# Transposing the second normalised rows from their SBUF tile instead of from a DRAM round trip, with the matching reordering, waits and buffer removal

A Trainium2 kernel in raw Bass, reviewed for correctness before it was run.

## The reference

~~~python
import numpy as np
import jax
import jax.numpy as jnp
def _softmax(x, axis=-1):
    return jax.nn.softmax(x, axis=axis)
def _gelu(x):
    return jax.nn.gelu(x, approximate=True)
def _silu(x):
    return jax.nn.silu(x)
def _sigmoid(x):
    return jax.nn.sigmoid(x)
def _layernorm(x, axis=-1, eps=1e-05):
    m = jnp.mean(x, axis=axis, keepdims=True)
    v = jnp.var(x, axis=axis, keepdims=True)
    return (x - m) / jnp.sqrt(v + eps)
def _scatter_add(tgt, idx, src, axis=0):
    return tgt.at[idx].add(src)
def _segment_sum(src, seg, n):
    return jax.ops.segment_sum(src, seg, n)
kernel_name = 'mk_flamingo_gated_d1_seqx_r8_5a0d71'
def setup_inputs(seed: int=0):
    np.random.seed(seed)
    _w = jnp.asarray
    def _rec_inputs():
        import jax
        import jax.numpy as jnp
        _rk = jax.random.key(seed)
        x = 7.22e-05 + 1 * jax.random.normal(jax.random.fold_in(_rk, 1), (32, 64, 512), jnp.float32)
        _lenS = 64 - jax.random.randint(jax.random.fold_in(_rk, 7), (32,), 0, max(1, 64 // 4) + 1, jnp.int32)
        _lenS2 = 64 - jax.random.randint(jax.random.fold_in(_rk, 8), (32,), 0, max(1, 64 // 4) + 1, jnp.int32)
        _ctx_4096P = jax.random.normal(jax.random.fold_in(_rk, 11), (32, 16, 512), jnp.float32)
        _ctx_4096c = jax.random.dirichlet(jax.random.fold_in(_rk, 511), 0.3 * jnp.ones((16,), jnp.float32), (32, 64))
        _ctx_4096t = jnp.einsum('bsk,bkd->bsd', _ctx_4096c, _ctx_4096P)
        _ctx_4096t = _ctx_4096t * jax.lax.rsqrt(jnp.mean(jnp.square(_ctx_4096t)) + 1e-12) * 0.953939
        ctx_4096 = 4.13588e-05 + 0.999923 * (_ctx_4096t + 0.3 * jax.random.normal(jax.random.fold_in(_rk, 611), (32, 64, 512), jnp.float32))
        _g = jax.random.normal(jax.random.fold_in(_rk, 9001), (2, 1), jnp.float32)
        _g = jnp.sign(_g) * jnp.maximum(jnp.abs(_g), 1.0) + (_g == 0) * 1.0
        g_xattn = _g[0]
        g_ffn = _g[1]
        return (x, ctx_4096, g_xattn, g_ffn)
    x, ctx_4096, g_xattn, g_ffn = _rec_inputs()
    def _L0_xattn_setup():
        import jax, jax.numpy as jnp
        import numpy as np
        HEADS = 8
        WINDOW = 16
        def _pointwise(W, b, t):
            return jnp.einsum('oc,bct->bot', W, t) + b[None, :, None]
        key = jax.random.key(seed)
        ks = jax.random.split(key, 10)
        B, C, T = (4, 64, 512)
        s = 0.02
        return {'x': jax.random.normal(ks[0], (B, C, T), jnp.float32), 'cond': jax.random.normal(ks[1], (B, C, T), jnp.float32), 'Wq': jax.random.normal(ks[2], (C, C), jnp.float32) * s, 'bq': jnp.zeros((C,), jnp.float32), 'Wk': jax.random.normal(ks[3], (C, C), jnp.float32) * s, 'bk': jnp.zeros((C,), jnp.float32), 'Wv': jax.random.normal(ks[4], (C, C), jnp.float32) * s, 'bv': jnp.zeros((C,), jnp.float32), 'Wo': jax.random.normal(ks[5], (C, C), jnp.float32) * s, 'bo': jnp.zeros((C,), jnp.float32)}
    _L0_xattn_all = _L0_xattn_setup()
    _L0_xattn_in = {k: v for k, v in _L0_xattn_all.items() if k in ('Wq', 'bq', 'Wk', 'bk', 'Wv', 'bv', 'Wo', 'bo')}
    del _L0_xattn_all
    def _L0_ffn_setup():
        import jax, jax.numpy as jnp
        import numpy as np
        N_STREAMS = 4
        DIM = 128
        SINKHORN_ITERS = 50
        SINKHORN_TAU = 0.1
        RMS_EPS = 1.1920929e-07
        def sinkhorn_log(logits, num_iters=SINKHORN_ITERS, tau=SINKHORN_TAU):
            Z = logits / tau
            u0 = jnp.zeros(Z.shape[:-1], Z.dtype)
            v0 = jnp.zeros_like(u0)
            def step(carry, _):
                u, v = carry
                u = -jax.nn.logsumexp(Z + v[..., None, :], axis=-1)
                v = -jax.nn.logsumexp(Z + u[..., :, None], axis=-2)
                return ((u, v), None)
            (u, v), _ = jax.lax.scan(step, (u0, v0), None, length=num_iters)
            return jnp.exp(Z + u[..., :, None] + v[..., None, :])
        key = jax.random.key(seed)
        ks = jax.random.split(key, 6)
        B, T = (4, 256)
        n, C = (N_STREAMS, DIM)
        wd = n * C
        x = jax.random.normal(ks[0], (B, T, wd), dtype=jnp.float32)
        W_res = 0.01 * jax.random.normal(ks[1], (n * n, wd), dtype=jnp.float32)
        W_pre = 0.01 * jax.random.normal(ks[2], (n, wd), dtype=jnp.float32)
        W_post = 0.01 * jax.random.normal(ks[3], (n, wd), dtype=jnp.float32)
        H_res_base = jnp.full((n, n), -0.5, dtype=jnp.float32)
        H_res_base = H_res_base.at[jnp.arange(n), jnp.arange(n)].set(0.0)
        H_pre_base = jnp.zeros((n,), dtype=jnp.float32).at[0].set(1.0)
        H_post_base = jnp.zeros((n,), dtype=jnp.float32)
        gate = jnp.array([5.0], dtype=jnp.float32)
        W_branch = 1.0 / np.sqrt(C) * jax.random.normal(ks[4], (C, C), dtype=jnp.float32)
        return {'x': x, 'W_res': W_res, 'W_pre': W_pre, 'W_post': W_post, 'H_res_base': H_res_base, 'H_pre_base': H_pre_base, 'H_post_base': H_post_base, 'gate': gate, 'W_branch': W_branch}
    _L0_ffn_all = _L0_ffn_setup()
    _L0_ffn_in = {k: v for k, v in _L0_ffn_all.items() if k in ('W_res', 'W_pre', 'W_post', 'H_res_base', 'H_pre_base', 'H_post_base', 'gate', 'W_branch')}
    del _L0_ffn_all
    return {'x': x, 'ctx_4096': ctx_4096, 'g_xattn': g_xattn, 'g_ffn': g_ffn, 'L0_xattn_Wq': _L0_xattn_in['Wq'], 'L0_xattn_bq': _L0_xattn_in['bq'], 'L0_xattn_Wk': _L0_xattn_in['Wk'], 'L0_xattn_bk': _L0_xattn_in['bk'], 'L0_xattn_Wv': _L0_xattn_in['Wv'], 'L0_xattn_bv': _L0_xattn_in['bv'], 'L0_xattn_Wo': _L0_xattn_in['Wo'], 'L0_xattn_bo': _L0_xattn_in['bo'], 'L0_ffn_W_res': _L0_ffn_in['W_res'], 'L0_ffn_W_pre': _L0_ffn_in['W_pre'], 'L0_ffn_W_post': _L0_ffn_in['W_post'], 'L0_ffn_H_res_base': _L0_ffn_in['H_res_base'], 'L0_ffn_H_pre_base': _L0_ffn_in['H_pre_base'], 'L0_ffn_H_post_base': _L0_ffn_in['H_post_base'], 'L0_ffn_gate': _L0_ffn_in['gate'], 'L0_ffn_W_branch': _L0_ffn_in['W_branch']}
def reference(x, ctx_4096, g_xattn, g_ffn, L0_xattn_Wq, L0_xattn_bq, L0_xattn_Wk, L0_xattn_bk, L0_xattn_Wv, L0_xattn_bv, L0_xattn_Wo, L0_xattn_bo, L0_ffn_W_res, L0_ffn_W_pre, L0_ffn_W_post, L0_ffn_H_res_base, L0_ffn_H_pre_base, L0_ffn_H_post_base, L0_ffn_gate, L0_ffn_W_branch):
    import jax
    import jax.numpy as jnp
    def _L0_xattn_ref(x, cond, Wq, bq, Wk, bk, Wv, bv, Wo, bo):
        import jax, jax.numpy as jnp
        import numpy as np
        HEADS = 8
        WINDOW = 16
        def _pointwise(W, b, t):
            return jnp.einsum('oc,bct->bot', W, t) + b[None, :, None]
        B, C, T = x.shape
        H, W = (HEADS, WINDOW)
        hd = C // H
        scale = hd ** (-0.5)
        pad_left = W // 2
        pad_right = W - pad_left - 1
        q = _pointwise(Wq, bq, x)
        k = _pointwise(Wk, bk, cond)
        v = _pointwise(Wv, bv, cond)
        k = jnp.pad(k, ((0, 0), (0, 0), (pad_left, pad_right)))
        v = jnp.pad(v, ((0, 0), (0, 0), (pad_left, pad_right)))
        idx = jnp.arange(T)[:, None] + jnp.arange(W)[None, :]
        k_win = k[:, :, idx].reshape(B, H, hd, T, W)
        v_win = v[:, :, idx].reshape(B, H, hd, T, W)
        qh = q.reshape(B, H, hd, T)
        dots = jnp.einsum('bhdt,bhdtw->bhtw', qh, k_win) * scale
        attn = jax.nn.softmax(dots, axis=-1)
        out = jnp.einsum('bhtw,bhdtw->bhdt', attn, v_win)
        out = out.reshape(B, C, T)
        return _pointwise(Wo, bo, out)
    def _L0_ffn_ref(x, W_res, W_pre, W_post, H_res_base, H_pre_base, H_post_base, gate, W_branch):
        import jax, jax.numpy as jnp
        import numpy as np
        N_STREAMS = 4
        DIM = 128
        SINKHORN_ITERS = 50
        SINKHORN_TAU = 0.1
        RMS_EPS = 1.1920929e-07
        def sinkhorn_log(logits, num_iters=SINKHORN_ITERS, tau=SINKHORN_TAU):
            Z = logits / tau
            u0 = jnp.zeros(Z.shape[:-1], Z.dtype)
            v0 = jnp.zeros_like(u0)
            def step(carry, _):
                u, v = carry
                u = -jax.nn.logsumexp(Z + v[..., None, :], axis=-1)
                v = -jax.nn.logsumexp(Z + u[..., :, None], axis=-2)
                return ((u, v), None)
            (u, v), _ = jax.lax.scan(step, (u0, v0), None, length=num_iters)
            return jnp.exp(Z + u[..., :, None] + v[..., None, :])
        B, T, nC = x.shape
        n = N_STREAMS
        C = nC // n
        x_norm = x * jax.lax.rsqrt(jnp.mean(x * x, axis=-1, keepdims=True) + RMS_EPS)
        H_res_logits = (x_norm @ W_res.T).reshape(B, T, n, n) + H_res_base
        H_pre_logits = x_norm @ W_pre.T + H_pre_base
        H_post_logits = x_norm @ W_post.T + H_post_base
        H_res = sinkhorn_log(H_res_logits)
        H_pre = jax.nn.softmax(H_pre_logits, axis=-1)
        H_post = jax.nn.softmax(H_post_logits, axis=-1)
        g = jax.nn.sigmoid(gate)[0]
        I = jnp.eye(n, dtype=H_res.dtype)
        H_res = (1.0 - g) * I + g * H_res
        x_streams = x.reshape(B, T, n, C)
        x_pre = jnp.einsum('btnc,btn->btc', x_streams, H_pre)
        y = x_pre @ W_branch
        x_mixed = jnp.einsum('btij,btjc->btic', H_res, x_streams)
        y_distributed = jnp.einsum('btc,btn->btnc', y, H_post)
        return (x_mixed + y_distributed).reshape(B, T, nC)
    x = x + jnp.tanh(g_xattn[0]) * _L0_xattn_ref(_layernorm(x, axis=-1), ctx_4096, L0_xattn_Wq, L0_xattn_bq, L0_xattn_Wk, L0_xattn_bk, L0_xattn_Wv, L0_xattn_bv, L0_xattn_Wo, L0_xattn_bo)
    x = x + jnp.tanh(g_ffn[0]) * _L0_ffn_ref(_layernorm(x, axis=-1), L0_ffn_W_res, L0_ffn_W_pre, L0_ffn_W_post, L0_ffn_H_res_base, L0_ffn_H_pre_base, L0_ffn_H_post_base, L0_ffn_gate, L0_ffn_W_branch)
    return x
_drawn_inputs = setup_inputs
def setup_inputs(seed=0):
    import zlib
    import numpy as np
    out = dict(_drawn_inputs(seed))
    spreads = {'L0_xattn_bq': (0.0, 0.8),
     'L0_xattn_bk': (0.0, 2.0),
     'L0_xattn_bv': (0.0, 0.642),
     'L0_xattn_bo': (0.0, 0.1),
     'L0_ffn_H_post_base': (0.0, 0.335)}
    factors = {'ctx_4096': 8.0, 'L0_xattn_Wq': 8.0, 'L0_xattn_Wk': 8.0, 'L0_xattn_Wv': 8.0}
    for name, (base, spread) in spreads.items():
        noise = np.random.default_rng([zlib.crc32(name.encode()), seed]).standard_normal(out[name].shape)
        drawn = base * np.exp(spread * noise) if base else spread * noise
        out[name] = jnp.asarray(drawn.astype(out[name].dtype))
    for name, factor in factors.items():
        out[name] = (out[name] * factor).astype(out[name].dtype)
    return out
~~~

## The kernel before

This version passed the check below.

Parts that the change does not touch are left out, as marked.

~~~python
from contextlib import ExitStack
import numpy as np
import concourse.bass as bass
from concourse import mybir
F32 = mybir.dt.float32
BF16 = mybir.dt.bfloat16
ALU = mybir.AluOpType
ACT = mybir.ActivationFunctionType
AX = mybir.AxisListType
P = 128
B, C, T = 32, 64, 512
HEADS, WINDOW = 8, 16
HD = C // HEADS
SCALE = float(HD) ** -0.5
PAD = WINDOW // 2
U, V = 4, 4
TB = 32
NTB = T // TB
KW = 48
NBLK = NTB + 1
TP = NBLK * TB
VW = TB + 1
PAIRS = B // 2
GT = 4
NG = NTB // GT
GROUPS = PAIRS * NG
NS, DIM = 4, 128
NTOK = B * C
TILES = NTOK * NS // P
QT = P // TB
NLOG = NS * NS + 2 * NS
NG1 = NS + 1
ITERS = 50
TAU = 0.1
LN_EPS = 1e-5
RMS_EPS = 1.1920929e-07
NEG = -1e30
LIFT = 2.0 ** 100
LN_LIFT = 100 * float(np.log(2.0))
C_BQ, C_BK, C_BV, C_BO, C_GX, C_GF, C_GATE, C_BASE = 0, 1, 2, 3, 4, 5, 6, 7
NSMALL = C_BASE + NLOG
K_ID, K_MASK, K_TOK, K_HEAD = 0, P, P + KW, 2 * P + KW
NCONST = K_HEAD + V
NPICK = NS * P + 2 * (NS - 1)
HALVES = 2 * (ITERS - 1)
STREAMS = 3
UNROLL = 7
assert (ITERS - 1) % UNROLL == 0
class Step:
    def __init__(self, i, c, per=2):
        self.i, self.c, self.per, self.fixed = i, c, per, isinstance(i, int)
    def at(self, off):
        return Step(self.i, self.c + off, self.per)
    def exists(self):
        return not self.fixed or 0 <= self.p < PAIRS
    @property
    def p(self):
# ... lines 58 to 61 left out
    @property
    def uses(self):
        return self.i * (self.per // 2) + (self.c // 2 + 1)
class Group:
# ... lines 66 to 77 left out
def build(nc, x, ctxin, small, consts, pick_rows, w4, wl, wb, out, xn_dram):
    with ExitStack() as ctx:
        def sb(name, shape, dt=F32):
            return ctx.enter_context(nc.sbuf_tensor(name, shape, dt))
        def pb(name, shape):
            return ctx.enter_context(nc.psum_tensor(name, shape, F32))
        def sem(name):
            return ctx.enter_context(nc.semaphore(name))
        def sem2(name):
            return [sem(f"{name}{b}") for b in range(2)]
        small_sb = sb("small_sb", [P, NSMALL])
# ... lines 89 to 91 left out
        wl_sb = sb("wl_sb", [P, NS, NLOG])
        wb_sb = sb("wb_sb", [P, DIM])
        ident = consts_sb[:, K_ID:K_ID + P]
        head_mask = consts_sb[:, K_HEAD:K_HEAD + V]
        ident_bf = sb("ident_bf", [P, P], BF16)
# ... lines 97 to 101 left out
        x_res = [sb(f"x_res{b}", [P, T]) for b in range(2)]
        xn = [sb(f"xn{b}", [P, T]) for b in range(2)]
        v_sb = [sb(f"v_sb{b}", [P, TP]) for b in range(2)]
        q_bd = [sb(f"q_bd{b}", [P, NTB, U, TB]) for b in range(2)]
        k_bd = [sb(f"k_bd{b}", [P, V, TP]) for b in range(2)]
        v_t = [sb(f"v_t{b}", [P, NBLK, VW]) for b in range(2)]
        v_bd = [sb(f"v_bd{b}", [P, U, NBLK, VW]) for b in range(2)]
        stats1 = sb("stats1", [P, 6])
        mv1 = [sb(f"mv1_{b}", [P, 2]) for b in range(2)]
        ln1 = [sb(f"ln1_{b}", [P, 4]) for b in range(2)]
        negmax = [sb(f"negmax{b}", [P, GT * V]) for b in range(2)]
        prob = [sb(f"prob{b}", [P, GT * V, 2 * TB]) for b in range(2)]
        prob_t = [sb(f"prob_t{b}", [P, 2, GT, P]) for b in range(2)]
        den = [sb(f"den{b}", [P, GT, U]) for b in range(2)]
        rden = [sb(f"rden{b}", [P, GT, U]) for b in range(2)]
        o_t = [sb(f"o_t{b}", [P, NTB * U, HD]) for b in range(2)]
        o_c = [sb(f"o_c{b}", [P, T]) for b in range(2)]
        x2 = [sb(f"x2_{b}", [P, T]) for b in range(2)]
        stats2 = sb("stats2", [P, 6])
        mv2 = [sb(f"mv2_{b}", [P, 2]) for b in range(2)]
        ln2 = [sb(f"ln2_{b}", [P, 4]) for b in range(2)]
        xn2 = [sb(f"xn2_{b}", [P, T]) for b in range(2)]
        mv_all = sb("mv_all", [P, PAIRS, 2])
        xr = [sb(f"xr{b}", [P, QT, DIM]) for b in range(2)]
        xr_all = sb("xr_all", [P, PAIRS, QT * DIM])
        xr_t = [sb(f"xr_t{b}", [P, QT * P]) for b in range(2)]
        z_all = sb("z_all", [P, PAIRS, QT * DIM])
        logit = sb("logit", [P, PAIRS, NLOG])
        s_ps = [pb(f"s_ps{b}", [P, 2, 512]) for b in range(2)]
        o_ps = pb("o_ps", [P, GT, 256])
        l_ps = o_ps[:, 0, U * VW:U * VW + NLOG]
        a_ps = pb("a_ps", [P, 512])
        b_ps = pb("b_ps", [P, 512])
        NZERO = 13
        small_ld, w_ld, const_ld, wf_ld = (sem(s) for s in ("small_ld", "w_ld", "const_ld", "wf_ld"))
        zeroed, cleared, const_rdy, gain_rdy, settled = (
            sem(s) for s in ("zeroed", "cleared", "const_rdy", "gain_rdy", "settled"))
        act_g, vec_g = sem("act_g"), sem("vec_g")
        x_ld, c_ld, r_ld, xr_ld = sem2("x_ld"), sem2("c_ld"), sem2("r_ld"), sem2("xr_ld")
        vx, xn_st = sem2("vx"), sem2("xn_st")
        st1_raw, st1, ln1_a, y1, nw1, xn_rdy = (sem(s) for s in ("st1_raw", "st1", "ln1_a", "y1", "nw1", "xn_rdy"))
        q_mm, k_mm, v_mm, q_ev, k_ev, v_ev, vt = (sem(s) for s in ("q_mm", "k_mm", "v_mm", "q_ev", "k_ev", "v_ev", "vt"))
        sc, mx, sub, ex, tr, pv, dn, rd, ov, nrm = (
            sem(s) for s in ("sc", "mx", "sub", "ex", "tr", "pv", "dn", "rd", "ov", "nrm"))
        oc, wo, xres, x2_rdy = sem("oc"), sem("wo"), sem("xres"), sem("x2_rdy")
        st2_raw, st2, mvc, ln2_a, y2, nw2, xn2_rdy = (
            sem(s) for s in ("st2_raw", "st2", "mvc", "ln2_a", "y2", "nw2", "xn2_rdy"))
        xt_mm, xt_ev, l_mm, l_ev, z_mm, z_ev = (sem(s) for s in ("xt_mm", "xt_ev", "l_mm", "l_ev", "z_mm", "z_ev"))
        def settle(eng):
            eng.sem_inc(settled, 1)
        def run_pairs(eng, program, after_first=lambda: None):
            program(Step(-1, 0))
            after_first()
            program(Step(-1, 1))
            for i in (0, 1):
                for c in range(2):
                    program(Step(i, c))
            with eng.Fori(2, PAIRS // 2 - 1) as i:
                for c in range(2):
                    program(Step(i, c))
            for i in (PAIRS // 2 - 1, PAIRS // 2):
                for c in range(2):
# ... lines 164 to 169 left out
        xn_pair = xn_dram.rearrange("(q r) n -> q r n", r=P)
        xn_tile = xn_dram.rearrange("(q t r) (j n) -> q (r j) t n", t=QT, r=TB, j=NS)
        def pick(ap, s):
            return ap[bass.ds(s.p, 1)].rearrange("a r n -> (a r) n")
        def pick_tile(ap, s):
            return ap[bass.ds(s.p, 1)].rearrange("a r t n -> (a r) t n")
        hbd = [sb(f"hbd{b}", [P, QT, TB, NS]) for b in range(2)]
        gbd = [sb(f"gbd{b}", [P, QT, TB, NS]) for b in range(2)]
        h_tok = sb("h_tok", [P, PAIRS, NS, NS])
        g_tok = sb("g_tok", [P, PAIRS, NS, NG1])
        h_row = sb("h_row", [P, QT, PAIRS, NS])
        g_row = sb("g_row", [P, QT, PAIRS, NG1])
        tok = sb("tok", [P, 8, PAIRS])
        gates = sb("gates", [P, PAIRS, 2, NS])
# ... lines 184 to 193 left out
        g_rdy, gz_mm, gz_ev, y_rdy = sem("g_rdy"), sem("gz_mm"), sem("gz_ev"), sem("y_rdy")
        h_rdy, hx_mm, out_rdy = sem2("h_rdy"), sem("hx_mm"), sem("out_rdy")
        cuts = [PAIRS * k // STREAMS for k in range(STREAMS + 1)]
        streams = [slice(cuts[k], cuts[k + 1]) for k in range(STREAMS)]
# ... lines 198 to 204 left out
        def flat(t):
            return t[:].rearrange("p a b -> p (a b)") if len(t.shape) == 3 else t[:].rearrange("p a b c -> p (a b c)")
        out_rows = out.rearrange("b c n -> (b c) n").rearrange("(q t r) (j n) -> q (r j) t n", t=QT, r=TB, j=NS)
        m_ps = [s_ps[0][:, 0, :], s_ps[1][:, 0, :], s_ps[0][:, 1, :], s_ps[1][:, 1, :]]
        h_bd = hbd + gbd
        tok_mask = consts_sb[:, K_TOK:K_TOK + P].rearrange("p (t i) -> p t i", i=NS).unsqueeze(1)\
            .broadcast_to([P, QT, TB, NS])
        def run_mix(eng, program, per=2):
            for c in range(per):
# ... lines 214 to 219 left out
        def own_token(t, s):
            return of_pair(t, s, slice(0, NS)).unsqueeze(2).broadcast_to([P, QT, TB, NS])
        def tiles(t):
            return t.rearrange("p (t n) -> p t n", t=QT)
        def refine_and_apply(eng, s, mv, ln, step, src, dst, done):
            var, y, t = mv[:, 1:2], ln[:, 1:2], ln[:, 2:3]
            settle(eng)
            eng.tensor_scalar(t, var, LN_EPS, y, ALU.add, ALU.mult).then_inc(step, 1)
            eng.wait_ge(step, s.p * 3 + 1)
            settle(eng)
            eng.tensor_scalar(ln[:, 3:4], t, y, -0.5, ALU.mult, ALU.mult).then_inc(step, 1)
            eng.wait_ge(step, s.p * 3 + 2)
            settle(eng)
            eng.tensor_scalar(t, ln[:, 3:4], 1.5, y, ALU.add, ALU.mult).then_inc(step, 1)
            eng.wait_ge(step, s.p * 3 + 3)
            settle(eng)
            eng.tensor_scalar(dst, src, mv[:, 0:1], t, ALU.subtract, ALU.mult).then_inc(done, 1)
        def normalise_input(eng, s2):
# ... lines 238 to 241 left out
        with nc.Block() as block:
            @block.sync
            def _(sp):
                def load_x(s):
                    sp.dma_start(x_in[s.b][:], pick(x_pair, s)).then_inc(x_ld[s.b], 16)
                def load_ctx(s):
                    sp.dma_start(ctx_in[s.b][:], pick(ctx_pair, s)).then_inc(c_ld[s.b], 16)
                load_x(Step(0, 0))
                sp.dma_start(small_sb[:], small).then_inc(small_ld, 16)
                sp.dma_start(w4_sb[:], w4).then_inc(w_ld, 16)
                load_ctx(Step(0, 0))
                sp.dma_start(consts_sb[:], consts).then_inc(const_ld, 16)
                load_x(Step(0, 1))
                load_ctx(Step(0, 1))
                sp.dma_start(wl_sb[:], wl).then_inc(wf_ld, 16)
                sp.dma_start(wb_sb[:], wb).then_inc(wf_ld, 16)
                sp.dma_start(pick_sb[:], pick_rows).then_inc(pick_ld, 16)
                def pair(s):
                    s2, s1, m1, m2 = s.at(2), s.at(1), s.at(-1), s.at(-2)
                    if s2.exists() and s.exists():
                        sp.wait_ge(xn_rdy, s.p + 1)
                        load_x(s2)
                        sp.wait_ge(v_mm, s.p + 1)
                        settle(sp)
                        load_ctx(s2)
                    if s.exists():
                        if m2.exists():
                            sp.wait_ge(x2_rdy, m2.p + 1)
                            settle(sp)
                        sp.dma_start(x_res[s.b][:], pick(x_pair, s)).then_inc(r_ld[s.b], 16)
                    if m2.exists():
                        sp.wait_ge(xn2_rdy, m2.p + 1)
                        sp.dma_start(pick(xn_pair, m2), xn2[m2.b][:]).then_inc(xn_st[m2.b], 16)
                    if m2.exists():
                        sp.wait_ge(xn_st[m2.b], m2.uses * 16)
                        settle(sp)
                        if m2.at(-2).exists():
                            sp.wait_ge(xt_mm, m2.p - 1)
                        sp.dma_start(xr[m2.b][:], pick_tile(xn_tile, m2)).then_inc(xr_ld[m2.b], 16)
                    if s1.exists():
                        sp.wait_ge(vt, s1.p + 1)
                        settle(sp)
                        last = Group(s1.at(-2), NG - 1)
                        if s1.fixed and s1.p == 0:
                            sp.wait_ge(cleared, 3)
                        if last.exists():
                            sp.wait_ge(pv, last.n + 1)
                        for u in range(U):
                            r = slice(TB * u, TB * u + TB)
                            sp.dma_start(v_bd[s1.b][r, u, :, :], v_t[s1.b][r, :, :]).then_inc(vx[s1.b], 16)
                run_pairs(sp, pair)
                for k in range(4):
                    q = slice(k * PAIRS // 4, (k + 1) * PAIRS // 4)
                    sp.dma_start(xr_all[:, q].rearrange("p q (t n) -> p q t n", t=QT),
                                 xn_tile[q].rearrange("q p t n -> p q t n")).then_inc(xr_all_ld, 16)
                def store(s):
                    sp.wait_ge(out_rdy, s.p + 1)
                    settle(sp)
                    sp.dma_start(pick_tile(out_rows, s), tiles(row(z_all, s))).then_inc(out_st, 16)
                run_mix(sp, store)
                sp.wait_ge(out_st, 16 * PAIRS)
            @block.tensor
            def _(pe):
                pe.wait_ge(w_ld, 16)
                def scores(n):
                    s = n.step
                    if n.g == 0 and s.fixed and s.p == 0:
                        pe.wait_ge(const_rdy, 2)
                        pe.wait_ge(zeroed, NZERO)
                        pe.wait_ge(const_ld, 16)
                    if n.g == 0:
                        pe.wait_ge(q_ev, s.p + 1)
                        pe.wait_ge(k_ev, s.p + 1)
                    if n.at(-2).exists():
                        pe.wait_ge(sub, n.n - 1)
                    for h in range(2):
                        bank = s_ps[n.b][:, h, 0:2 * V * KW]
                        pe.matmul(bank, ident_bf[:], mask_bf[:].unsqueeze(1).broadcast_to([P, 2 * V, KW]),
                                  start=True, stop=False, skip_group_check=True)
                        for e in range(2):
                            tb = n.g * GT + 2 * h + e
                            t0 = tb * TB
                            mm = pe.matmul(s_ps[n.b][:, h, e * V * KW:(e + 1) * V * KW],
                                           q_bd[s.b][:, tb].rearrange("p u t -> p (u t)"),
                                           k_bd[s.b][:, :, t0:t0 + KW], start=False, stop=(e == 1), skip_group_check=True)
                    mm.then_inc(sc, 1)
                def values(n):
                    s = n.step
                    if n.g == 0:
                        pe.wait_ge(vx[s.b], s.uses * 16 * U)
                    pe.wait_ge(tr, n.n + 1)
                    if n.at(-1).exists():
                        pe.wait_ge(ov, n.n)
                    for e in range(GT):
                        for k in range(2):
                            mm = pe.matmul(o_ps[:, e, 0:U * VW], prob_t[n.b][:, k, e, :],
                                           v_bd[s.b][:, :, n.g * GT + e + k, :], start=(k == 0), stop=(k == 1))
                    mm.then_inc(pv, 1)
                def rows_transposed(m, s1):
                    pe.wait_ge(xr_ld[m.b], m.uses * 16)
                    if s1.exists():
                        pe.wait_ge(v_ev, s1.p + 1)
                    else:
                        pe.wait_ge(z_ev, m.p)
                    for t in range(QT):
                        mm = pe.transpose(a_ps[:, t * P:(t + 1) * P], xr[m.b][:, t, :], ident)
                    mm.then_inc(xt_mm, 1)
                def logits(m):
                    if m.fixed and m.p == 0:
                        pe.wait_ge(wf_ld, 32)
                    pe.wait_ge(xt_ev, m.p + 1)
                    before = Group(m, 3 * NG - 2)
                    pe.wait_ge(ov, before.n + 1 if before.exists() else GROUPS)
                    for j in range(NS):
                        mm = pe.matmul(l_ps, xr_t[m.b][:, j:QT * P:NS], wl_sb[:, j, :],
                                       start=(j == 0), stop=(j == NS - 1))
                    mm.then_inc(l_mm, 1)
                def branch(m, s1):
                    if s1.exists():
                        pe.wait_ge(q_ev, s1.p + 1)
                    for t in range(QT):
                        mm = pe.matmul(a_ps[:, t * DIM:(t + 1) * DIM], xr_t[m.b][:, t * P:(t + 1) * P], wb_sb[:],
                                       start=True, stop=True)
                    mm.then_inc(z_mm, 1)
                def pair(s):
                    s1, m1, m2, m3 = s.at(1), s.at(-1), s.at(-2), s.at(-3)
                    for g in range(NG):
                        n = Group(s, g)
                        if n.exists():
                            scores(n)
                        if g == 1 and m3.exists():
                            logits(m3)
                        if n.at(-2).exists():
                            values(n.at(-2))
                        draining = s.fixed and s.p >= PAIRS
                        if g == 3 and m2.exists() and not draining:
                            rows_transposed(m2, s1)
                        if g == 3 and m1.exists():
                            pe.wait_ge(oc, m1.p + 1)
                            if s1.exists():
                                pe.wait_ge(k_ev, s1.p + 1)
                            pe.matmul(b_ps[:], w4_sb[:, 3, :], o_c[m1.b][:], start=True, stop=True).then_inc(wo, 1)
                        if g == 3 and m2.exists() and draining:
                            rows_transposed(m2, s1)
                        if g == 0 and s1.exists():
                            pe.wait_ge(xn_rdy, s1.p + 1)
                            if m3.exists():
                                pe.wait_ge(xt_ev, m3.p + 1)
                            elif s.exists():
                                pe.wait_ge(v_ev, s.p + 1)
                            pe.matmul(a_ps[:], w4_sb[:, 0, :], xn[s1.b][:], start=True, stop=True).then_inc(q_mm, 1)
                        if g == 1 and s1.exists():
                            pe.wait_ge(c_ld[s1.b], s1.uses * 16)
                            if m2.exists():
                                pe.wait_ge(x2_rdy, m2.p + 1)
                            elif s.exists():
                                pe.wait_ge(k_ev, s.p + 1)
                            pe.matmul(b_ps[:], w4_sb[:, 1, :], ctx_in[s1.b][:], start=True, stop=True).then_inc(k_mm, 1)
                        if g == 1 and m3.exists():
                            branch(m3, s1)
                        if g == 2 and s1.exists():
                            if m3.exists():
                                pe.wait_ge(z_ev, m3.p + 1)
                            else:
                                pe.wait_ge(q_ev, s1.p + 1)
                            pe.matmul(a_ps[:], w4_sb[:, 2, :], ctx_in[s1.b][:], start=True, stop=True).then_inc(v_mm, 1)
                run_pairs(pe, pair)
                pe.wait_ge(sub, GROUPS)
                pe.wait_ge(z_ev, PAIRS)
                pe.wait_ge(l_ev, PAIRS)
                def to_rows(src, n, dst, done):
                    for t in range(QT):
                        for j in range(NS):
                            c0 = t * P + NS - 1 - j
                            mm = pe.matmul(dst[:, t * PAIRS * n:(t + 1) * PAIRS * n].rearrange("p (a k) -> p a k", k=n),
                                           pick_sb[:, c0:c0 + P], src[:, :, j, :], start=(j == 0), stop=(j == NS - 1))
                    mm.then_inc(done, 1)
                def branch_mixed(s):
                    pe.wait_ge(g_rdy, s.p + 1)
                    if s.at(-2).exists():
                        pe.wait_ge(gz_ev, s.p - 1)
                    for t in range(QT):
                        mm = pe.matmul(m_ps[s.b][:, t * DIM:(t + 1) * DIM], gbd[s.b][:, t].rearrange("p a i -> p (a i)"),
                                       row(z_all, s)[:, t * DIM:(t + 1) * DIM], start=True, stop=True)
                    mm.then_inc(gz_mm, 1)
                def rows_mixed(s):
                    pe.wait_ge(h_rdy[s.b], s.uses)
                    if s.at(-4).exists():
                        pe.wait_ge(out_rdy, s.p - 3)
                    for t in range(QT):
                        mm = pe.matmul(m_ps[s.c % 4][:, t * DIM:(t + 1) * DIM],
                                       h_bd[s.c % 4][:, t].rearrange("p a i -> p (a i)"),
                                       row(xr_all, s)[:, t * DIM:(t + 1) * DIM], start=True, stop=True)
                    mm.then_inc(hx_mm, 1)
                pe.wait_ge(pick_ld, 16)
                pe.wait_ge(vec_b, VB["g"])
                to_rows(g_tok, NG1, a_ps, g_mv)
                run_mix(pe, branch_mixed)
                pe.wait_ge(vec_b, VB["h"])
# ... lines 441 to 445 left out
            def _(v):
# ... lines 447 to 456 left out
                def clear():
                    v.wait_ge(const_ld, 16)
                    v.tensor_copy(ident_bf[:], ident).then_inc(const_rdy, 1)
                    v.tensor_copy(mask_bf[:], consts_sb[:, K_MASK:K_MASK + KW]).then_inc(const_rdy, 1)
                    v.wait_ge(act_g, 3)
# ... lines 462 to 477 left out
                def pair(s):
                    s2, s1, m1, m2, m3 = s.at(2), s.at(1), s.at(-1), s.at(-2), s.at(-3)
                    for g in range(NG):
                        n = Group(s, g)
                        if g == 3 and s2.fixed and s2.p == 0:
                            normalise_input(v, s2)
                        if g == 2 and s.fixed and s.p == PAIRS + 1:
                            deviations()
                        if g == 3 and m1.exists():
                            v.wait_ge(nrm, m1.p * NG + NG)
                            if m1.at(-2).exists():
                                v.wait_ge(wo, m1.p - 1)
                            v.transpose(o_c[m1.b][:], o_t[m1.b][:].rearrange("p a d -> p (a d)")).then_inc(oc, 1)
                        if n.exists():
                            scores = s_ps[n.b][:, :, 0:2 * V * KW].rearrange("p h (a k) -> p h a k", k=KW)
                            v.wait_ge(sc, n.n + 1)
                            v.tensor_reduce(negmax[n.b][:].rearrange("p (h a) -> p h a", h=2), scores,
                                            AX.X, ALU.max, negate=True).then_inc(mx, 1)
                            v.wait_ge(mx, n.n + 1)
                            if n.at(-2).exists():
                                v.wait_ge(tr, n.n - 1)
                            v.tensor_tensor(prob[n.b][:, :, 0:KW].rearrange("p (h a) k -> p h a k", h=2), scores,
                                            negmax[n.b][:].rearrange("p (h a) -> p h a", h=2).unsqueeze(3)
                                            .broadcast_to([P, 2, 2 * V, KW]), ALU.add).then_inc(sub, 1)
                        if g == 1 and m2.exists():
                            v.wait_ge(y2, m2.p + 1)
                            if m2.at(-2).exists():
                                v.wait_ge(xn_st[m2.b], (m2.uses - 1) * 16)
                            refine_and_apply(v, m2, mv2[m2.b], ln2[m2.b], nw2, x2[m2.b][:], xn2[m2.b][:], xn2_rdy)
                        if n.at(-3).exists():
                            m = n.at(-3)
                            v.wait_ge(dn, m.n + 1)
                            if m.at(-2).exists():
                                v.wait_ge(nrm, m.n - 1)
                            v.reciprocal(rden[m.b][:], den[m.b][:]).then_inc(rd, 1)
                        if n.at(-1).exists():
                            m = n.at(-1)
                            v.wait_ge(ex, m.n + 1)
                            if m.at(-2).exists():
                                v.wait_ge(pv, m.n - 1)
                            v.transpose(prob_t[m.b][:].rearrange("p k e (a t) -> p k (e a) t", t=TB),
                                        prob[m.b][:].rearrange("p a (k s) -> p k a s", k=2)).then_inc(tr, 1)
                        if g == 2 and s2.exists():
                            v.wait_ge(x_ld[s2.b], s2.uses * 16)
                            if s.at(1).exists():
                                v.wait_ge(st1, s2.p)
                            v.bn_stats(stats1[:], x_in[s2.b][:]).then_inc(st1_raw, 1)
                            v.wait_ge(st1_raw, s2.p + 1)
                            if s.exists():
                                v.wait_ge(xn_rdy, s.p + 1)
                            settle(v)
                            v.bn_aggr(mv1[s2.b][:], stats1[:]).then_inc(st1, 1)
                        if g == 3 and s1.exists():
                            v.wait_ge(v_ev, s1.p + 1)
                            if m1.exists():
                                v.wait_ge(vx[s1.b], (s1.uses - 1) * 16 * U)
                            v.transpose(v_t[s1.b][:, :, 0:TB], v_sb[s1.b][:].rearrange("p (a t) -> p a t", t=TB))\
                                .then_inc(vt, 1)
                        if g == 0 and m2.exists():
                            v.wait_ge(wo, m2.p + 1)
                            v.wait_ge(xres, m2.p + 1)
                            if m2.at(-2).exists():
                                v.wait_ge(xn2_rdy, m2.p - 1)
                            v.scalar_tensor_tensor(x2[m2.b][:], b_ps[:], gains[:, 0:1], x_res[m2.b][:],
                                                   ALU.mult, ALU.add).then_inc(x2_rdy, 1)
# ... lines 543 to 546 left out
                            v.wait_ge(st2_raw, m2.p + 1)
                            settle(v)
                            v.bn_aggr(mv2[m2.b][:], stats2[:]).then_inc(st2, 1)
                            v.wait_ge(st2, m2.p + 1)
# ... lines 551 to 661 left out
            def _(a):
# ... lines 663 to 667 left out
                def pair(s):
                    s2, s1, m2, m3 = s.at(2), s.at(1), s.at(-2), s.at(-3)
                    for g in range(NG):
                        n = Group(s, g)
                        if g == 1 and s1.exists():
                            a.wait_ge(q_mm, s1.p + 1)
                            if s1.fixed and s1.p < 2:
                                a.wait_ge(cleared if s1.p else zeroed, 3 if s1.p else NZERO)
                            if s1.at(-2).exists():
                                a.wait_ge(sc, s1.at(-1).p * NG)
                            for u in range(U):
                                r = slice(TB * u, TB * u + TB)
                                ins = a.activation(q_bd[s1.b][r, :, u, :],
                                                   a_ps[r, :].rearrange("p (a t) -> p a t", t=TB),
                                                   ACT.Identity, bias=small_sb[r, C_BQ:C_BQ + 1])
                            ins.then_inc(q_ev, 1)
                        if g == 2 and m3.exists():
                            a.wait_ge(z_mm, m3.p + 1)
                            a.copy(row(z_all, m3), a_ps[:]).then_inc(z_ev, 1)
                        if g == 2 and s1.exists():
                            a.wait_ge(k_mm, s1.p + 1)
                            if s1.fixed and s1.p == 0:
                                a.wait_ge(gain_rdy, 3)
                                a.wait_ge(const_ld, 16)
                            for h in range(V):
                                ins = a.activation(k_bd[s1.b][:, h, PAD:PAD + T], b_ps[:], ACT.Identity,
                                                   scale=head_mask[:, h:h + 1], bias=bk_head[:, h:h + 1])
                            ins.then_inc(k_ev, 1)
                        if g == 3 and s1.exists():
                            a.wait_ge(v_mm, s1.p + 1)
                            if s1.at(-2).exists():
                                a.wait_ge(vt, s1.p - 1)
                            a.activation(v_sb[s1.b][:, PAD:PAD + T], a_ps[:], ACT.Identity,
                                         bias=small_sb[:, C_BV:C_BV + 1]).then_inc(v_ev, 1)
                        if g == 3 and s2.exists():
                            a.wait_ge(st1, s2.p + 1)
                            if s.exists():
                                a.wait_ge(xn_rdy, s.p + 1)
                            a.activation(ln1[s2.b][:, 0:1], mv1[s2.b][:, 1:2], ACT.Ln, bias=LN_EPS).then_inc(ln1_a, 1)
                            a.wait_ge(ln1_a, s2.p + 1)
                            a.activation(ln1[s2.b][:, 1:2], ln1[s2.b][:, 0:1], ACT.Exp, scale=-0.5).then_inc(y1, 1)
                        if g == 3 and m2.exists():
                            a.wait_ge(xt_mm, m2.p + 1)
                            if m2.at(-2).exists():
                                a.wait_ge(z_mm, m2.p - 1)
                            a.copy(xr_t[m2.b][:], a_ps[:]).then_inc(xt_ev, 1)
                        if g == 2 and s.fixed and s.p == PAIRS + 1:
                            deviations()
                        if n.exists():
                            a.wait_ge(sub, n.n + 1)
                            a.activation(prob[n.b][:, :, 0:KW], prob[n.b][:, :, 0:KW], ACT.Exp, scale=SCALE).then_inc(ex, 1)
                        if g == 1 and m3.exists():
                            a.wait_ge(l_mm, m3.p + 1)
                            if n.at(-2).exists():
                                a.wait_ge(pv, n.n - 1)
                            a.copy(row(logit, m3), l_ps).then_inc(l_ev, 1)
                        if n.at(-2).exists():
                            m = n.at(-2)
                            a.wait_ge(pv, m.n + 1)
                            if m.at(-2).exists():
                                a.wait_ge(rd, m.n - 1)
                            o_all = o_ps[:, :, 0:U * VW].rearrange("p e (u w) -> p e u w", w=VW)
                            a.copy(den[m.b][:], o_all[:, :, :, TB]).then_inc(dn, 1)
                            if m.g == 0 and m.step.at(-2).exists():
                                a.wait_ge(oc, m.step.p - 1)
                            for h in range(V):
                                r = slice(TB * h, TB * h + TB)
                                dst = o_t[m.step.b][r, m.g * GT * U:(m.g + 1) * GT * U, :]
                                ins = a.copy(dst.rearrange("p (e u) d -> p e u d", u=U),
                                             o_all[r, :, :, h * HD:(h + 1) * HD])
                            ins.then_inc(ov, 1)
                        if g == 0 and m2.exists():
                            a.wait_ge(st2, m2.p + 1)
                            if m2.at(-2).exists():
                                a.wait_ge(xn2_rdy, m2.p - 1)
                            a.activation(ln2[m2.b][:, 0:1], mv2[m2.b][:, 1:2], ACT.Ln, bias=LN_EPS).then_inc(ln2_a, 1)
                            a.wait_ge(ln2_a, m2.p + 1)
# ... lines 745 to 790 left out
                def copy_branch(s):
                    a.wait_ge(gz_mm, s.p + 1)
                    a.copy(row(z_all, s), m_ps[s.b]).then_inc(gz_ev, 1)
                def seven(i, copies=False):
                    for it in range(UNROLL):
# ... lines 796 to 799 left out
                a.wait_ge(g_mv, 1)
                a.copy(flat(g_row), a_ps[:, 0:QT * PAIRS * NG1]).then_inc(g_row_rdy, 1)
                seven(1)
                with a.Fori(2, 2 + PAIRS // 4) as i:
# ... lines 804 to 806 left out
                a.wait_ge(h_mv, 1)
                a.copy(flat(h_row), b_ps[:, 0:QT * PAIRS * NS]).then_inc(h_row_rdy, 1)
            @block.gpsimd
            def _(pool):
                pool.memset(q_bd[0][:], 0.0).then_inc(zeroed, 1)
                def pair(s):
                    s2, m1 = s.at(2), s.at(-1)
                    for g in range(NG):
                        n = Group(s, g)
                        if g == 3 and s2.exists() and not (s2.fixed and s2.p == 0):
                            normalise_input(pool, s2)
                        if n.at(-3).exists():
# ... lines 819 to 824 left out
                        if g == 0 and m1.exists():
                            if m1.fixed and m1.p == 0:
                                pool.wait_ge(gain_rdy, 3)
                            pool.wait_ge(r_ld[m1.b], m1.uses * 16)
                            settle(pool)
                            pool.tensor_scalar(x_res[m1.b][:], x_res[m1.b][:], gains[:, 3:4], None,
                                               ALU.add).then_inc(xres, 1)
# ... lines 832 to 838 left out
                def add_mean(s):
                    pool.wait_ge(gz_ev, s.p + 1)
                    y = tiles(row(z_all, s))
                    pool.tensor_tensor(y, y, of_pair(g_row, s, slice(NS, NG1)).broadcast_to([P, QT, DIM]),
                                       ALU.add).then_inc(y_rdy, 1)
                pool.wait_ge(g_row_rdy, 1)
# ... lines 845 to 856 left out
VB = {"w": 10, "z_sub": 18, "gates_sub": 20, "row_sum": 21, "col_sub": 24, "col_sum": 27, "col_ln": 30, "g": 32, "h": 34}
def kernel(**inputs):
# ... lines 859 to 886 left out
    wl = np.concatenate([a["L0_ffn_W_res"], a["L0_ffn_W_pre"], a["L0_ffn_W_post"]])
    wl = np.ascontiguousarray(wl.reshape(NLOG, NS, DIM).transpose(2, 1, 0))
    pick_rows = np.zeros((P, NPICK), f32)
    pick_rows[np.arange(P), NS * np.arange(P) + NS - 1] = 1.0
# ... lines 891 to 893 left out
    aps = [nc.dram_tensor(k, val.shape, F32, kind="ExternalInput").ap() for k, val in arrays.items()]
    out = nc.dram_tensor("out", (B, C, T), F32, kind="ExternalOutput").ap()
    xn_dram = nc.dram_tensor("xn_scratch", (NTOK, T), F32, kind="Internal").ap()
# ... lines 897 to 900 left out
~~~

## The change

The logits and branch matmuls need the second layer norm's rows transposed, with token and stream interleaved along the free axis. Instead of storing `xn2`, reloading it as `xr` in tile layout and transposing that, the tensor engine now transposes `xn2` directly, one 128-column stream at a time. The scalar engine's PSUM evacuation performs the interleave. The DRAM store remains for the later bulk load of `xr_all`, so the per-pair reload, its buffers and its semaphores go away, and the sync queue waits for the stores once at the end.

~~~diff
--- before.py
+++ after.py
@@ -121,9 +121,8 @@
         mv2 = [sb(f"mv2_{b}", [P, 2]) for b in range(2)]
         ln2 = [sb(f"ln2_{b}", [P, 4]) for b in range(2)]
         xn2 = [sb(f"xn2_{b}", [P, T]) for b in range(2)]
         mv_all = sb("mv_all", [P, PAIRS, 2])
-        xr = [sb(f"xr{b}", [P, QT, DIM]) for b in range(2)]
         xr_all = sb("xr_all", [P, PAIRS, QT * DIM])
         xr_t = [sb(f"xr_t{b}", [P, QT * P]) for b in range(2)]
         z_all = sb("z_all", [P, PAIRS, QT * DIM])
         logit = sb("logit", [P, PAIRS, NLOG])
@@ -136,9 +135,9 @@
         small_ld, w_ld, const_ld, wf_ld = (sem(s) for s in ("small_ld", "w_ld", "const_ld", "wf_ld"))
         zeroed, cleared, const_rdy, gain_rdy, settled = (
             sem(s) for s in ("zeroed", "cleared", "const_rdy", "gain_rdy", "settled"))
         act_g, vec_g = sem("act_g"), sem("vec_g")
-        x_ld, c_ld, r_ld, xr_ld = sem2("x_ld"), sem2("c_ld"), sem2("r_ld"), sem2("xr_ld")
+        x_ld, c_ld, r_ld = sem2("x_ld"), sem2("c_ld"), sem2("r_ld")
         vx, xn_st = sem2("vx"), sem2("xn_st")
         st1_raw, st1, ln1_a, y1, nw1, xn_rdy = (sem(s) for s in ("st1_raw", "st1", "ln1_a", "y1", "nw1", "xn_rdy"))
         q_mm, k_mm, v_mm, q_ev, k_ev, v_ev, vt = (sem(s) for s in ("q_mm", "k_mm", "v_mm", "q_ev", "k_ev", "v_ev", "vt"))
         sc, mx, sub, ex, tr, pv, dn, rd, ov, nrm = (
@@ -271,14 +270,8 @@
                         sp.dma_start(x_res[s.b][:], pick(x_pair, s)).then_inc(r_ld[s.b], 16)
                     if m2.exists():
                         sp.wait_ge(xn2_rdy, m2.p + 1)
                         sp.dma_start(pick(xn_pair, m2), xn2[m2.b][:]).then_inc(xn_st[m2.b], 16)
-                    if m2.exists():
-                        sp.wait_ge(xn_st[m2.b], m2.uses * 16)
-                        settle(sp)
-                        if m2.at(-2).exists():
-                            sp.wait_ge(xt_mm, m2.p - 1)
-                        sp.dma_start(xr[m2.b][:], pick_tile(xn_tile, m2)).then_inc(xr_ld[m2.b], 16)
                     if s1.exists():
                         sp.wait_ge(vt, s1.p + 1)
                         settle(sp)
                         last = Group(s1.at(-2), NG - 1)
@@ -289,8 +282,10 @@
                         for u in range(U):
                             r = slice(TB * u, TB * u + TB)
                             sp.dma_start(v_bd[s1.b][r, u, :, :], v_t[s1.b][r, :, :]).then_inc(vx[s1.b], 16)
                 run_pairs(sp, pair)
+                for stored in xn_st:
+                    sp.wait_ge(stored, 16 * PAIRS // 2)
                 for k in range(4):
                     q = slice(k * PAIRS // 4, (k + 1) * PAIRS // 4)
                     sp.dma_start(xr_all[:, q].rearrange("p q (t n) -> p q t n", t=QT),
                                  xn_tile[q].rearrange("q p t n -> p q t n")).then_inc(xr_all_ld, 16)
@@ -337,15 +332,15 @@
                             mm = pe.matmul(o_ps[:, e, 0:U * VW], prob_t[n.b][:, k, e, :],
                                            v_bd[s.b][:, :, n.g * GT + e + k, :], start=(k == 0), stop=(k == 1))
                     mm.then_inc(pv, 1)
                 def rows_transposed(m, s1):
-                    pe.wait_ge(xr_ld[m.b], m.uses * 16)
+                    pe.wait_ge(xn2_rdy, m.p + 1)
                     if s1.exists():
                         pe.wait_ge(v_ev, s1.p + 1)
                     else:
                         pe.wait_ge(z_ev, m.p)
-                    for t in range(QT):
-                        mm = pe.transpose(a_ps[:, t * P:(t + 1) * P], xr[m.b][:, t, :], ident)
+                    for j in range(NS):
+                        mm = pe.transpose(a_ps[:, j * P:(j + 1) * P], xn2[m.b][:, j * P:(j + 1) * P], ident)
                     mm.then_inc(xt_mm, 1)
                 def logits(m):
                     if m.fixed and m.p == 0:
                         pe.wait_ge(wf_ld, 32)
@@ -372,18 +367,15 @@
                         if g == 1 and m3.exists():
                             logits(m3)
                         if n.at(-2).exists():
                             values(n.at(-2))
-                        draining = s.fixed and s.p >= PAIRS
-                        if g == 3 and m2.exists() and not draining:
+                        if g == 3 and m2.exists():
                             rows_transposed(m2, s1)
                         if g == 3 and m1.exists():
                             pe.wait_ge(oc, m1.p + 1)
                             if s1.exists():
                                 pe.wait_ge(k_ev, s1.p + 1)
                             pe.matmul(b_ps[:], w4_sb[:, 3, :], o_c[m1.b][:], start=True, stop=True).then_inc(wo, 1)
-                        if g == 3 and m2.exists() and draining:
-                            rows_transposed(m2, s1)
                         if g == 0 and s1.exists():
                             pe.wait_ge(xn_rdy, s1.p + 1)
                             if m3.exists():
                                 pe.wait_ge(xt_ev, m3.p + 1)
@@ -502,8 +494,9 @@
                         if g == 1 and m2.exists():
                             v.wait_ge(y2, m2.p + 1)
                             if m2.at(-2).exists():
                                 v.wait_ge(xn_st[m2.b], (m2.uses - 1) * 16)
+                                v.wait_ge(xt_mm, m2.p - 1)
                             refine_and_apply(v, m2, mv2[m2.b], ln2[m2.b], nw2, x2[m2.b][:], xn2[m2.b][:], xn2_rdy)
                         if n.at(-3).exists():
                             m = n.at(-3)
                             v.wait_ge(dn, m.n + 1)
@@ -709,9 +702,10 @@
                         if g == 3 and m2.exists():
                             a.wait_ge(xt_mm, m2.p + 1)
                             if m2.at(-2).exists():
                                 a.wait_ge(z_mm, m2.p - 1)
-                            a.copy(xr_t[m2.b][:], a_ps[:]).then_inc(xt_ev, 1)
+                            a.copy(xr_t[m2.b][:].rearrange("p (k j) -> p j k", j=NS),
+                                   a_ps[:].rearrange("p (j k) -> p j k", j=NS)).then_inc(xt_ev, 1)
                         if g == 2 and s.fixed and s.p == PAIRS + 1:
                             deviations()
                         if n.exists():
                             a.wait_ge(sub, n.n + 1)
~~~

## The check

The check is the build for the chip, then a run in the instruction-level simulator with its race detector on. The run must end, and the outputs must be finite and agree with the reference within bounds. The ways it can end:

A. it passes
B. a data race: two accesses to the same memory (SBUF, PSUM or DRAM) that nothing orders, a PSUM bank conflict among them
C. a semaphore race: a wait that different increments can meet, or an increment or clear that is not ordered with a wait and can change what the wait sees
D. deadlock or hang: instructions wait on each other for ever, whether the build finds the cycle, the simulator stops, or the run times out
E. NaN or inf turns up in an output or on the way
F. wrong values: finite, but they differ from the reference by more than the check allows
G. a read of memory that was never written or still holds another tile's data, or an access out of bounds
H. the build refuses the kernel: no space, an operand or instruction that the hardware rules do not allow, or a check of the builder such as low-precision accumulation
I. the chip stops the program with an error

## The review, before the run

**Layout, the first suspicion.**
- Formerly `xr[(r j), t, n] = xn2[32t+r, 128j+n]`. Transposing tile t put that value at column `128t + 4r + j = 4k + j`, with token `k = 32t + r`.
- Now `a_ps[n, 128j+k] = xn2[k, 128j+n]`. The copy views `xr_t` as `"p (k j) -> p j k"` and `a_ps` as `"p (j k) -> p j k"`, so `xr_t[n, 4k+j]` receives the same value.
- `logits` (`j:QT*P:NS`) and `branch` (`t*P:(t+1)*P`) therefore read what they did before. All 512 columns are written, in fp32 throughout, and both views are 128×4×128.

**`xn2`, the buffer with a new reader.**
- Vector writes it in the last instruction of `refine_and_apply`, which increments `xn2_rdy`. PE now waits `xn2_rdy, m.p + 1`, so the read follows the write.
- Reuse comes two pairs later and has two readers to outlast. The store is covered by `xn_st[m2.b], (m2.uses - 1) * 16`. The transposes are covered by the new `v.wait_ge(xt_mm, m2.p - 1)`.
- Pair m2-2 brings `xt_mm` to exactly `m2.p - 1`. The increment sits on the last of four in-order transposes. The old reload of `xr` relied on the same guarantee.

**`xn_st` without the wait on each trip.**
- The next store on one of these semaphores needs `xn2_rdy`. Vector gives that only after seeing the previous store's full 16, so two stores never share a count in flight.
- `uses` checks out: in step i, m2 has `i + (c-2)//2 + 1 = i`, which is the right ordinal.
- Each semaphore ends at 8 × 16 = 128, and the new wait is `16 * PAIRS // 2` = 128. Both waits precede the four `xr_all` loads, so every DRAM write is ordered before its read.

**Sync running further ahead.** The other transfers each keep their own guard:
- `x_in` by `xn_rdy`.
- `ctx_in` by `v_mm`.
- `x_res` by `x2_rdy`.
- `v_bd` by `vt` and `pv`.
- `v_t` by `vx` on vector.

None of them borrowed ordering from the removed `xn_st` or `xt_mm` waits.

**`a_ps`.**
- Transposes still wait for `v_ev` of s1, or `z_ev, m.p` when s1 is gone. At step 15, `z_ev` ≥ 13 is met by pair 12's copy. At step 16, ≥ 14 is met by pair 13's.
- The next Q matmul or branch waits on `xt_ev`. `xr_t` reuse keeps `z_mm, m2.p - 1`. No new bank overlap appears.

**Drain order and deadlock.**
- Only step 16 changes order: transposes of pair 14 now precede the output projection of pair 15.
- The transposes need `xn2_rdy` ≥ 15 and `z_ev` ≥ 14. Vector's step 16, g=1 supplies the first, needing `wo` ≥ 15 (PE step 15) and `xt_mm` ≥ 13 (PE step 14). Scalar's step 16, g=2 supplies the second, after PE's g=1 branch.
- Neither depends on the projection now placed later. Vector's g=3 transpose, which feeds `oc`, comes after its g=1 work. At step 17 there is no projection.
- In steady state the new vector wait looks back two steps. PE's new wait is a prerequisite of the DMA wait it replaced, so no cycle is added.
- Projection 15 overwrites `b_ps`, which vector read for pair 14 at g=0. PE now also has `xn2_rdy` ≥ 15 behind it, so the ordering holds.

**Build.**
- `pick_tile` and `xn_tile` are still defined and used. SBUF use falls by 4 KiB per partition.
- Each transpose is 128×128 fp32 with the same `ident`, and the four outputs fill one bank. The permuted scalar write has a 16-byte step into SBUF, which is an ordinary access pattern.
- Omitted lines could still name `xr` or `xr_ld`, but every visible use is gone.

**Least trusted place:** the `xn2` reuse guard, since vector must outlast both a DMA and PE. The numbers close it. The final pair of waits has no `settle`, but neither does the existing `xn2` store after its wait.

Chances: A 93%, B 2%, C 1%, D 1%, E 0.3%, F 1%, G 0.5%, H 1%, I 0.2%.

Forecast: A.

## The result

The version passed the check.

## Which parts matter

Each of these was run through the same check:

- the change without its part at lines 376 to 385 (from `draining = s.fixed and s.p >= PAIRS`) of the kernel before: passed the check

## Why

The version passed, so each risky place below has a visible ordering that agrees with the result. The failures described for a slip are read from the code and were not run.

**Layout.** PE writes `a_ps[:, j * P:(j + 1) * P]` from `xn2[m.b][:, j * P:(j + 1) * P]`, so PSUM column 128j + k holds stream j of token k. The evacuation pairs `"p (k j) -> p j k"` on `xr_t` with `"p (j k) -> p j k"` on `a_ps`, so the value lands in column 4k + j. `logits` reads `j:QT*P:NS` and `branch` reads `t * P:(t + 1) * P`, both in that order. Had the old flat `a.copy(xr_t[m2.b][:], a_ps[:])` stayed, each stride-4 slice would have mixed streams: finite but wrong values.

**Reading `xn2`.** The increment of `xn2_rdy` sits on the instruction that writes `dst`, once per pair. PE waits for `m.p + 1`.

**Overwriting `xn2`.**
- The overwrite is held behind the store by `v.wait_ge(xn_st[m2.b], (m2.uses - 1) * 16)`. With the in-loop wait on the sync queue gone, this is the only visible line that does so for pair 15. It also keeps two stores from filling one semaphore at the same time.
- The overwrite is held behind the transposes by `v.wait_ge(xt_mm, m2.p - 1)`, and there is a second cover. At g = 0 of the same step, vector passes `v.wait_ge(wo, m2.p + 1)`. That projection runs in PE's step m2.p + 1, while the transposes of pair m2 - 2 ran one step earlier, in step m2.p. PE completes matmuls in program order, so `wo` already implies they are done. Whether the race detector would accept that without the new wait is not run.

**DRAM scratch.** The final loop waits for `16 * PAIRS // 2` = 128 on each half of `xn_st`, which is 8 stores of 16. During the loop, `xn2_rdy` reaches the sync queue only after vector has seen the store two pairs back, so pairs up to 13 were already covered. Pairs 14 and 15 were not. Without the two waits, the load with k = 3 (pairs 12 to 15) could have raced with those stores.

**`a_ps` and `xr_t`.** The transposes wait for `v_ev` of s1, or for `z_ev, m.p` once s1 no longer exists (from step 15). Later users wait for `xt_ev`. `xr_t` is reused only after `z_mm, m2.p - 1`.

**Drain order.** `draining` matters only at s.p = 16, because m1 does not exist at 17. The run that left this part out passed, so the projection may stand on either side of the transposes, and the reorder is not needed for correctness. The same run shows that the projection into `b_ps` does not depend on the `xn2_rdy` wait before it in that step.

**Not settled.** No run removes the `xt_mm` wait, the final `xn_st` waits or the permuted copy. What `settle` contributes is not shown, beyond the fact that the final waits pass without it.

## On a chip

On a chip the read-back of the DRAM scratch rests on the full semaphore count meaning that the stored rows have landed in DRAM, which the Trainium skill's "DMA: Bandwidth & Descriptors" page states. Speed is left open: the evacuation now writes fp32 at a step of 16 bytes, and the skill's "SBUF — State Buffer" page says SBUF cachelines are 16 bytes and that each access crossing to a new line pays a penalty. No run shown gives the time of that copy or of the reload that the change removes.

## The review in hindsight

The forecast of A was right. Two steps decided it: the index algebra from `128j+k` to `4k + j`, checked against both consumers, and the separate treatment of the two readers of `xn2`, the store and the transposes. The drain analysis, "Only step 16 changes order", agrees with the extra run, which passed with the old order kept.

Two points were weaker. The review named the `xn2` reuse guard as least trusted and closed it with counts, but it did not notice that `v.wait_ge(wo, m2.p + 1)` already puts vector behind those transposes through PE order. Two places with a single visible guard are the `xn_st` wait on vector, for the overwrite by pair 15, and the final pair of waits on the sync queue, which alone order the stores of pairs 14 and 15 before the last load.

The missing `settle` was dismissed by comparison with the `xn2` store, which has one wait before it, while the new place has two in a row. The `v_bd` block is no closer precedent, because `cleared` is waited on for pair 0 alone, where there is no earlier pair for the `pv` wait. Two waits in a row with no `settle` between do stand on vector, for example `v.wait_ge(wo, m2.p + 1)` and `v.wait_ge(xres, m2.p + 1)`.

## What to carry to other kernels

When an in-loop wait on a DMA is removed, find who still consumes that semaphore's count, and work out which of the last transfers no remaining wait covers before the data is read back. When a buffer gains a second reader, list each reader with its own release before the overwrite. When a transpose changes which axis it cuts along, follow one element through to every consumer's slice. A reordering bundled into such a change may not matter: here the old drain order passed as well.
